# A change to a kernel

A Trainium2 kernel in raw Bass. Each change is traced through the code before it is run; then its result is given, and at the end why.

## The inputs

From the reference program:

~~~python
kernel_name = 'mk_decoder_preln_d1_seqx_r4_b4bb73'
~~~

The reference program's inputs, by name, type and shape:

~~~text
x: float32 [4, 512, 256]
ctx_1024: float32 [4, 512, 256]
L0_attn_w_qkv: float32 [768, 256]
L0_attn_w_proj: float32 [256, 256]
L0_attn_b_proj: float32 [256]
L0_attn_rel_bias_table: float32 [32, 16]
L0_xattn_igate_kernel: float32 [768, 4]
L0_xattn_igate_bias: float32 [4]
L0_xattn_fgate_kernel: float32 [768, 4]
L0_xattn_fgate_bias: float32 [4]
L0_xattn_rms_scale: float32 [64]
L0_ffn_Wq: float32 [256, 256]
L0_ffn_bq: float32 [256]
L0_ffn_Wk: float32 [256, 256]
L0_ffn_bk: float32 [256]
L0_ffn_Wv: float32 [256, 256]
L0_ffn_bv: float32 [256]
L0_ffn_Wo: float32 [256, 256]
L0_ffn_bo: float32 [256]
L0_ffn_Wg: float32 [256, 8]
L0_ffn_bg: float32 [8]
L0_ffn_W1: float32 [8, 256, 1024]
L0_ffn_b1: float32 [8, 1024]
L0_ffn_W2: float32 [8, 1024, 256]
L0_ffn_b2: float32 [8, 256]
~~~

## The kernel

This version passes the check below. Parts that the changes do not touch are left out, as marked.

~~~python
from contextlib import ExitStack
import numpy as np
import concourse.bass as bass
from concourse import mybir
ALU = mybir.AluOpType
ACT = mybir.ActivationFunctionType
AX = mybir.AxisListType
F32 = mybir.dt.float32
F32R = mybir.dt.float32r
P = 128
BATCH, SEQ, CH = 4, 512, 256
TOKENS = BATCH * SEQ
TT = SEQ // P
CT = CH // P
HEADS, HD = 16, 16
GROUP = 4
GROUPS = HEADS // GROUP
UNITS = HEADS * TT
VW = 32
STRIP = SEQ + (TT - 1) * P
XH, XD = 4, 64
TRI = sum(SEQ - P * j for j in range(TT))
EXPERTS, HID = 8, 1024
HT = HID // P
BUCKETS, MAX_DISTANCE = 32, 128
LN_EPS, GATE_EPS, RMS_EPS = 1e-5, 1e-6, 1e-6
# ... lines 27 to 33 stand in the diff
def tiles_reversed(bank):
    return bass.AP(tensor=bank.tensor, offset=bank.offset + P - 1, ap=[list(bank.ap[0]), [P, TT], [-1, P]])
class Signal:
    def __init__(self, sem, per):
        self.sem, self.per = sem, per
    def wait(self, eng, turn, count):
        eng.wait_ge(self.sem, turn * self.per + count)
def build_layer(nc, x, ctx_in, w_qkv_t, w_proj_t, b_proj, rel_table, onehot, tri_mask,
# ... lines 42 to 48 left out
    with ExitStack() as whole:
        ps = whole.enter_context(nc.psum_tensor("ps", [P, 8, 512], F32))
        ident = whole.enter_context(nc.sbuf_tensor("ident", [P, P], F32))
# ... lines 52 to 61 left out
def attention_part(nc, ps, ident, x, w_qkv_t, w_proj_t, b_proj, rel_table, onehot, bias_dram, qk_dram, x2_dram):
    sems = []
    with ExitStack() as ctx:
        def sb(name, shape, dt=F32):
            return ctx.enter_context(nc.sbuf_tensor(name, shape, dt))
        def signal(name, per=1):
            sems.append(nc.alloc_semaphore(name))
            return Signal(sems[-1], per)
        strip = sb("strip", [P, HEADS, STRIP])
        w_qkv = sb("w_qkv", [P, CT, 3 * CH])
# ... lines 72 to 75 left out
        x_in = sb("x_in", [P, TT, CH])
        x2 = sb("x2", [P, TT, CH])
        xn = sb("xn", [P, TT, CH])
        xnT = sb("xnT", [P, CT, SEQ])
        att = sb("att", [P, TT, CH])
        attT = sb("attT", [P, CT, SEQ])
        stats = sb("stats", [P, TT, 6])
        mv = sb("mv", [P, TT, 2])
        rstd = sb("rstd", [P, 2, TT])
        qk_hi = sb("qk_hi", [P, 2, SEQ], F32R)
        qk_lo = sb("qk_lo", [P, 2, SEQ], F32R)
        q_stack = sb("q_stack", [P, 2, GROUP, SEQ], F32R)
        k_stack = sb("k_stack", [P, 2, GROUP, SEQ], F32R)
        values = sb("values", [P, TT, HEADS, VW])
        biased = sb("biased", [P, 4, SEQ])
        row_max = sb("row_max", [P, 4])
# ... lines 92 to 97 stand in the diff
        bias_line = signal("bias_line")
        bias_stored = signal("bias_stored")
        strip_loaded = signal("strip_loaded")
        stack_zero = signal("stack_zero")
        tick = signal("tick")
        x_loaded = signal("x_loaded", 16)
        x_biased = signal("x_biased", 1)
        x2_stored = signal("x2_stored", 16)
        ln_stats = signal("ln_stats", TT)
        ln_mv = signal("ln_mv", TT)
        ln_rstd = signal("ln_rstd", 2)
        ln_out = signal("ln_out", TT)
        xT_ps = signal("xT_ps", CT)
        xT_done = signal("xT_done", CT)
# ... lines 112 to 132 left out
        block = ctx.enter_context(nc.Block())
        first = GROUP * TT + T_LAG - 1
# ... lines 135 to 145 stand in the diff
            for step in range(AHEAD):
                at_step(0, step, True, False)
            with fori(0, BATCH - 1) as b:
                for step in range(AHEAD, END):
                    if step >= UNITS:
                        at_step(b + 1, step - UNITS, False, False)
# ... lines 152 to 164 stand in the diff
                sp.dma_start(to, of).then_inc(setup_loads.sem, 16)
# ... lines 166 to 175 stand in the diff
                for i, half in enumerate((qk_hi, qk_lo)):
                    sp.dma_start(qk_dram[b, m % 2, i, (m // 2) * P:(m // 2 + 1) * P, :], half[:, m % 2, :].bitcast(F32)) \
                        .then_inc(qk_stored[m // 2].sem, 16)
            def load_stacks(b, g):
                qk_stored[g // 2].wait(sp, b, 64)
                sp.sem_inc(tick.sem, 1)
                for which, stack, parts in ((0, q_stack, (0, 0, 1)), (1, k_stack, (0, 1, 0))):
                    for i, part in enumerate(parts):
# ... lines 184 to 186 left out
            def store_x2(b):
                x2_done.wait(sp, b, TT)
                sp.sem_inc(tick.sem, 1)
                sp.dma_start(x2_dram[b].rearrange("t p c -> p t c"), x2[:]).then_inc(x2_stored.sem, 16)
            def entry(b, first, last):
                scored.wait(sp, b, GROUP * TT)
                sp.sem_inc(tick.sem, 1)
# ... lines 194 to 196 left out
                if not last:
                    x_biased.wait(sp, b, 1)
                    sp.sem_inc(tick.sem, 1)
                    sp.dma_start(x_in[:], x[b + 1].rearrange("(t p) c -> p t c", p=P)).then_inc(x_loaded.sem, 16)
                scored.wait(sp, b, GROUP * TT * 2)
                sp.sem_inc(tick.sem, 1)
                load_stacks(b, 3)
                if not last:
                    for g in (0, 1):
                        store_halves(b + 1, 2 * g)
                        store_halves(b + 1, 2 * g + 1)
# ... lines 208 to 218 stand in the diff
            with sp.Fori(1, BATCH - 1) as b:
                entry(b, False, False)
# ... lines 221 to 224 left out
        def _(pool):
            pool.memset(ident[:], 0.0).then_inc(setup_pool.sem, 1)
            pool.memset(flip[:], 0.0).then_inc(setup_pool.sem, 1)
            pool.wait_ge(setup_pool.sem, 2)
            pool.affine_select(out=ident[:], in_=ident[:], compare_op=ALU.not_equal, fill=1.0, base=0,
                               pattern=[[-1, P]], channel_multiplier=1).then_inc(setup_pool.sem, 1)
            pool.affine_select(out=flip[:], in_=flip[:], compare_op=ALU.not_equal, fill=1.0, base=-(P - 1),
                               pattern=[[1, P]], channel_multiplier=1).then_inc(setup_pool.sem, 1)
            pool.memset(eps[:], LN_EPS).then_inc(setup_pool.sem, 1)
# ... lines 234 to 240 stand in the diff
                    if u == X_UNIT:
                        x_loaded.wait(pool, b, 16)
                        ln_out.wait(pool, b, TT)
                        x2_stored.wait(pool, b, 16)
                        pool.sem_inc(tick.sem, 1)
                        pool.tensor_tensor(x2[:], x_in[:], b_row[:].unsqueeze(1).to_broadcast([P, TT, CH]), ALU.add) \
                            .then_inc(x_biased.sem, 1)
                    maxed.wait(pool, b, u + 1)
                    pool.sem_inc(tick.sem, 1)
                    pool.tensor_scalar(biased[:, u % 4, :], biased[:, u % 4, :], -1.0, row_max[:, u % 4:u % 4 + 1],
                                       ALU.mult, ALU.add).then_inc(shifted.sem, 1)
        @block.scalar
        def _(act):
            def rstd_of(b):
                ln_mv.wait(act, b, TT)
                act.activation(rstd[:, 0, :], mv[:, :, 1], ACT.Ln, bias=eps[:, 0:1]).then_inc(ln_rstd.sem, 1)
                ln_rstd.wait(act, b, 1)
                act.activation(rstd[:, 1, :], rstd[:, 0, :], ACT.Exp, scale=-0.5).then_inc(ln_rstd.sem, 1)
# ... lines 259 to 269 stand in the diff
                if step % 2 == (T_LAG + 1) % 2 and 0 <= pair < UNITS // 2:
                    h, t = pair // 2, 2 * (pair % 2)
# ... lines 272 to 278 left out
                        .then_inc(exped.sem, 1)
                if step == ATT_T_STEP + FOLLOW:
# ... lines 281 to 322 stand in the diff
                if i == 0:
                    lo_done.wait(pe, b, 4)
                else:
                    v_done.wait(pe, b, i)
                for t in (2 * i, 2 * i + 1):
                    for c in range(CT):
                        mm = pe.matmul(ps[:, FRONT_BANK, (t % 2) * CH:(t % 2 + 1) * CH], xnT[:, c, t * P:(t + 1) * P],
                                       w_qkv[:, c, 2 * CH:3 * CH], start=(c == 0), stop=(c == CT - 1))
                mm.then_inc(v_ps.sem, 1)
            def at_step(b, step, first, last):
                if step < UNITS:
# ... lines 334 to 339 left out
                    pe.matmul(ps[:, SCORE_BANKS[step % 2], :], q_stack[:, g % 2, h % GROUP, t * P:(t + 1) * P],
                              k_stack[:, g % 2, h % GROUP, :], start=True, stop=True).then_inc(scored.sem, 1)
# ... lines 342 to 383 left out
                if step == PROJ_STEP:
                    attT_done.wait(pe, b, CT)
                    for t in range(TT):
                        for c in range(CT):
                            mm = pe.matmul(ps[:, (FRONT_BANK, OUT_BANK)[t // 2], (t % 2) * CH:(t % 2 + 1) * CH],
# ... lines 389 to 392 left out
                if not last:
                    if step in XT_STEP:
                        turn_x(b + 1, XT_STEP.index(step))
# ... lines 396 to 424 stand in the diff
            def copy_values(b, i, first):
                v_ps.wait(dve, b, i + 1)
                if not first:
                    av_done.wait(dve, b, 0)
                dve.tensor_copy(values[:, 2 * i:2 * i + 2, :, 0:HD],
                                ps[:, FRONT_BANK, :].rearrange("p (t h d) -> p t h d", t=2, h=HEADS)) \
                    .then_inc(v_done.sem, 1)
            def at_step(b, step, first, last):
                if step < UNITS:
                    h, t = step // TT, step % TT
                    scored.wait(dve, b, step + 1)
                    if t == 0:
                        dve.wait_ge(strip_loaded.sem, 16 * (h + 1))
                    if step >= 4 or not first:
                        turned.wait(dve, b, step - 3)
                    dve.sem_inc(tick.sem, 1)
                    at = (TT - 1 - t) * P
                    dve.tensor_tensor_reduce(out=biased[:, step % 4, :], in0=ps[:, SCORE_BANKS[step % 2], :],
                                             in1=strip[:, h, at:at + SEQ], scale=1.0, scalar=LOWEST,
                                             op0=ALU.add, op1=ALU.max, accum_out=row_max[:, step % 4:step % 4 + 1]) \
                        .then_inc(maxed.sem, 1)
                if step - FOLLOW in out_copy_step:
                    g = out_copy_step[step - FOLLOW]
                    av_done.wait(dve, b, g + 1)
                    dve.tensor_copy(out_t[:], ps[:, OUT_BANK, :]).then_inc(out_copied.sem, 1)
                if step - FOLLOW in ot_step:
# ... lines 451 to 455 left out
                    dve.tensor_tensor(
                        att[:, :, g * GROUP * HD:(g + 1) * GROUP * HD].rearrange("p t (h d) -> p t h d", h=GROUP),
                        turned_out[:, :, :, 0:HD],
                        r_sum[:].unsqueeze(3).to_broadcast([P, TT, GROUP, HD]), ALU.mult).then_inc(att_done.sem, 1)
                if step - FOLLOW in V_STEP:
                    copy_values(b, V_STEP.index(step - FOLLOW), first)
                if step == ATT_T_STEP + FOLLOW:
                    attT_ps.wait(dve, b, 2)
                    dve.tensor_copy(attT[:, 1, :], ps[:, OUT_BANK, :]).then_inc(attT_done.sem, 1)
                if step - FOLLOW in (PROJ_STEP, PROJ_STEP + 1):
                    i = step - FOLLOW - PROJ_STEP
                    x_biased.wait(dve, b, 1)
                    proj_ps.wait(dve, b, i + 1)
                    dve.tensor_tensor(x2[:, 2 * i:2 * i + 2, :],
# ... lines 470 to 490 stand in the diff
    nc.all_engine_barrier()
class MixingEntry:
# ... lines 493 to 496 left out
        self.bank = [4 * i + k for k in range(4)]
        self.x_in = sb(f"m_x_in{i}", [P, TT, CH])
        self.x3 = sb(f"x3_{i}", [P, TT, CH])
        self.xn = sb(f"m_xn{i}", [P, TT, CH])
        self.xnT = sb(f"m_xnT{i}", [P, CT, SEQ])
# ... lines 502 to 506 left out
        self.stats = sb(f"m_stats{i}", [P, TT, 6])
        self.mv = sb(f"m_mv{i}", [P, TT, 2])
        self.rstd = sb(f"m_rstd{i}", [P, 2, TT])
# ... lines 510 to 536 left out
        self.ln_stats = sig("m_ln_stats", 2 * TT)
        self.ln_mv = sig("m_ln_mv", 2 * TT)
        self.ln_rstd = sig("m_ln_rstd", 2 * 2)
        self.ln_out = sig("m_ln_out", 2 * TT)
        self.ctxT_ps = sig("ctxT_ps", CT)
        self.ctxT_done = sig("ctxT_done", CT)
        self.xT_ps = sig("m_xT_ps", 2 * CT)
        self.xT_done = sig("m_xT_done", 2 * CT)
# ... lines 545 to 590 left out
        self.gateT_done = sig("gateT_done", 1)
        self.stored = sig("m_stored", 16 * 2)
# ... lines 593 to 599 stand in the diff
        def sb(name, shape, dt=F32):
            return ctx.enter_context(nc.sbuf_tensor(name, shape, dt))
        def signal(name, per=1):
            return Signal(sems.enter_context(nc.semaphore(name)), per)
        w_ffn = sb("w_ffn", [P, 4, CT, CH])
        w_gate = sb("w_gate", [P, CT, EXPERTS])
        gate_raw = sb("gate_raw", [P, 3, CT, 2 * XH])
        gate_w = sb("gate_w", [P, 2, CT, F_ROW + XH])
# ... lines 608 to 614 left out
        bg_row, rms_row = small[:, 0:EXPERTS], small[:, EXPERTS:EXPERTS + XD]
        gate_cols = ((0, slice(0, XH)), (XH, slice(F_ROW, F_ROW + XH)))
# ... lines 617 to 623 stand in the diff
        def _(sp):
            def load_x(s, pair):
                sp.dma_start(s.x_in[:], x2_dram[pair * 2 + s.i].rearrange("t p c -> p t c")).then_inc(s.x_loaded.sem, 16)
# ... lines 627 to 634 left out
            def turn(pair, last):
                for s in halves:
                    if not last:
                        s.ctxT_ps.wait(sp, pair, CT)
                        sp.sem_inc(tick.sem, 1)
                        load_ctx(s, pair + 1)
                for s in halves:
                    s.line_steps.wait(sp, pair, 3)
                    sp.sem_inc(tick.sem, 1)
                    sp.dma_start(r_dram[pair * 2 + s.i], s.lines[0:XH, 2, :]).then_inc(s.r_stored.sem, 16)
                for s in halves:
                    s.r_stored.wait(sp, pair, 16)
                    sp.sem_inc(tick.sem, 1)
                    sp.dma_start(s.r_bc, r_dram[pair * 2 + s.i].rearrange("h n -> (h n)").partition_broadcast(P)
                                 .rearrange("p (h n) -> p h n", h=XH)).then_inc(s.r_loaded.sem, 16)
                if not last:
                    for s in halves:
                        s.lin_oT_ps.wait(sp, pair, XH)
                        sp.sem_inc(tick.sem, 1)
                        load_values(s, pair + 1)
                    for s in halves:
                        s.x3_steps.wait(sp, pair, 3)
                        sp.sem_inc(tick.sem, 1)
                        load_x(s, pair + 1)
                for s in halves:
                    s.base_done.wait(sp, pair, 2)
                    sp.sem_inc(tick.sem, 1)
                    sp.dma_start(base_dram[pair * 2 + s.i].rearrange("t p c -> p t c"), s.base).then_inc(s.stored.sem, 16)
                for s in halves:
                    s.gateT_done.wait(sp, pair, 2)
                    sp.sem_inc(tick.sem, 1)
# ... lines 666 to 677 stand in the diff
            loads += [(gate_col[at, :], gate_bias[col:col + XH, :]) for col, at in gate_cols]
            loads += [(w_ffn[:, i], w.rearrange("(c p) n -> p c n", p=P)) for i, w in enumerate((wq, wk, wv, wo))]
            assert len(loads) == SETUP_LOADS
            for to, of in loads:
                sp.dma_start(to, of).then_inc(setup_loads.sem, 16)
            for s in halves:
                sp.sem_inc(s.stored.sem, 32)
# ... lines 685 to 692 left out
            for s in halves:
                sp.wait_ge(s.stored.sem, 32 * (PAIRS + 1))
        @block.gpsimd
        def _(pool):
            pool.memset(eps[:, 0:1], LN_EPS).then_inc(setup_pool.sem, 1)
            pool.memset(eps[:, 1:2], RMS_EPS).then_inc(setup_pool.sem, 1)
            pool.memset(zeros[:], 0.0).then_inc(setup_pool.sem, 1)
# ... lines 700 to 706 stand in the diff
                    pool.tensor_tensor(s.xf0_bo, s.xn[:], rows[:, 1:2, :].to_broadcast([P, TT, CH]), ALU.add) \
                        .then_inc(s.xf0_biased.sem, 1)
                for s in halves:
                    s.xf_done.wait(pool, pair, TT)
                    pool.tensor_tensor(s.base, s.x3[:], s.xn[:], ALU.add).then_inc(s.base_done.sem, 1)
        @block.scalar
        def _(act):
            def rstd_of(s, pair, phase):
                s.ln_mv.wait(act, pair, TT * (phase + 1))
                act.activation(s.rstd[:, 0, :], s.mv[:, :, 1], ACT.Ln, bias=eps[:, 0:1]).then_inc(s.ln_rstd.sem, 1)
                s.ln_rstd.wait(act, pair, 2 * phase + 1)
                act.activation(s.rstd[:, 1, :], s.rstd[:, 0, :], ACT.Exp, scale=-0.5).then_inc(s.ln_rstd.sem, 1)
            def copy_oT(s, pair, h):
                s.lin_oT_ps.wait(act, pair, h + 1)
                if h >= 1:
# ... lines 722 to 728 stand in the diff
                    act.activation(s.ctxT[:, c, :], ps[:, s.bank[c], :], ACT.Copy).then_inc(s.ctxT_done.sem, 1)
            def x_copy(s, pair, phase):
                s.xT_ps.wait(act, pair, CT * phase + 1)
                act.activation(s.xnT[:, 0, :], ps[:, s.bank[2 - 2 * phase], :], ACT.Copy).then_inc(s.xT_done.sem, 1)
# ... lines 733 to 740 left out
            def decays(s, pair, h):
# ... lines 742 to 745 left out
                for j in range(TT):
                    bias = s.tiny[:, 8, j * XH + h:j * XH + h + 1]
                    at = tri_at[j]
# ... lines 749 to 772 left out
            def probs_copies(s, pair):
                for t in range(0, TT, 2):
                    s.pT_ps.wait(act, pair, t + 1)
                    act.activation(s.pT[:, :, t * P:(t + 1) * P], ps[:, s.bank[t], :].rearrange("p (k q) -> p k q", k=TT),
                                   ACT.Copy).then_inc(s.pT_done.sem, 1)
            def a_copy(s, pair):
                s.a_ps.wait(act, pair, 1)
                act.activation(s.aT[:, 0, :], ps[:, s.bank[0], :], ACT.Copy).then_inc(s.a_done.sem, 1)
            def xf_copies(s, pair):
                for c in range(CT):
                    s.xfT_ps.wait(act, pair, c + 1)
                    act.activation(s.xnT[:, c, :], ps[:, s.bank[c], :], ACT.Copy).then_inc(s.xfT_done.sem, 1)
# ... lines 785 to 832 left out
        def _(pe):
# ... lines 834 to 838 left out
            def lin_scores(s, pair, n):
# ... lines 840 to 843 left out
                pe.matmul(ps[:, s.bank[n % 2], 0:SEQ - P * j], s.ctxT[rows_of, h // 2, j * P:(j + 1) * P],
                          s.xnT[rows_of, h // 2, j * P:SEQ], start=True, stop=True).then_inc(s.lin_ps.sem, 1)
# ... lines 846 to 854 left out
            def turn_output(s, pair, h):
# ... lines 856 to 858 left out
                for t in range(TT):
                    mm = pe.transpose(ps[:, s.bank[3], t * (XD + 1):(t + 1) * (XD + 1)],
                                      s.lin_oT[0:XD + 1, t * P:(t + 1) * P], ident[0:XD + 1, 0:XD + 1])
                mm.then_inc(s.lin_out_ps.sem, 1)
# ... lines 863 to 868 stand in the diff
                                       start=(i == 0 and c == 0), stop=(i == 1 and c == CT - 1))
                mm.then_inc(s.gates_ps.sem, 1)
            def columns(s, pair):
                s.expm_done.wait(pe, pair, 1)
                for i, line in enumerate((1, 3)):
# ... lines 874 to 889 left out
            def turn_x(s, pair):
                s.ln_out.wait(pe, pair, 2 * TT)
                turn_rows(s.xn, s.bank[0:2], s.xT_ps)
            def qk_products(s, pair):
                s.xT_done.wait(pe, pair, 2 * CT)
                for i in range(2):
                    for c in range(CT):
                        bank = s.bank[2 + c] if i == 0 else s.bank[c]
                        for cc in range(CT):
                            mm = pe.matmul(ps[:, bank, :], w_ffn[:, i, cc, c * P:(c + 1) * P], s.xnT[:, cc, :],
                                           start=(cc == 0), stop=(cc == CT - 1))
                        mm.then_inc(s.qk_ps.sem, 1)
# ... lines 902 to 944 left out
            def logits(s, pair):
                s.xfT_done.wait(pe, pair, CT)
                for t in range(TT):
                    for c in range(CT):
                        mm = pe.matmul(ps[:, s.bank[2], t * EXPERTS:(t + 1) * EXPERTS], s.xnT[:, c, t * P:(t + 1) * P],
                                       w_gate[:, c, :], start=(c == 0), stop=(c == CT - 1))
                mm.then_inc(s.logit_ps.sem, 1)
            def turn_gates(s, pair):
                s.soft_steps.wait(pe, pair, 6)
                exps = s.tiny[:, 2:4, :].rearrange("p a b -> p (a b)").rearrange("p (t e) -> p t e", t=TT)
                for t in range(TT):
# ... lines 956 to 964 stand in the diff
                    s.ctx_loaded.wait(pe, pair, 16)
                    turn_rows(s.ctx_rows, s.bank[0:2], s.ctxT_ps)
                for s in halves:
                    s.ln_out.wait(pe, pair, TT)
                    s.gateT_done.wait(pe, pair, 1)
                    turn_rows(s.xn, s.bank[2:4], s.xT_ps)
                for s in halves:
                    gates(s, pair)
                for s in halves:
                    lin_scores(s, pair, 0)
                for s in halves:
# ... lines 976 to 981 stand in the diff
                scores(a, pair)
                turn_probs(a, pair)
                turn_x(b, pair)
                qk_products(b, pair)
# ... lines 986 to 999 left out
        def _(dve):
            def row_statistics(s, pair, phase, src):
                for t in range(TT):
                    dve.bn_stats(s.stats[:, t, :], src[:, t, :]).then_inc(s.ln_stats.sem, 1)
                for t in range(TT):
                    s.ln_stats.wait(dve, pair, TT * phase + t + 1)
                    dve.sem_inc(tick.sem, 1)
                    dve.bn_aggr(s.mv[:, t, :], s.stats[:, t, :]).then_inc(s.ln_mv.sem, 1)
            def normalise(s, pair, phase, src):
                s.ln_rstd.wait(dve, pair, 2 * phase + 2)
                for t in range(TT):
                    dve.tensor_scalar(s.xn[:, t, :], src[:, t, :], s.mv[:, t, 0:1], s.rstd[:, 1, t:t + 1],
                                      ALU.subtract, ALU.mult).then_inc(s.ln_out.sem, 1)
# ... lines 1013 to 1016 left out
            def x_copy(s, pair, phase):
                s.xT_ps.wait(dve, pair, CT * phase + 2)
                dve.tensor_copy(s.xnT[:, 1, :], ps[:, s.bank[3 - 2 * phase], :]).then_inc(s.xT_done.sem, 1)
            def gate_inputs(s, pair):
                s.gates_ps.wait(dve, pair, 1)
                s.stored.wait(dve, pair, 32)
                dve.tensor_scalar(s.lines[0:XH, 1, :], ps[F_ROW:F_ROW + XH, s.bank[1], :],
                                  gate_col[F_ROW:F_ROW + XH, 0:1], None, ALU.add).then_inc(s.gate_steps.sem, 1)
# ... lines 1025 to 1028 left out
            def gate_lines(s, pair):
# ... lines 1030 to 1034 left out
                dve.tensor_tensor_scan(s.lines[0:XH, 0, :], s.lines[0:XH, 3, :], zeros[0:XH, :], 0.0,
                                       ALU.add, ALU.add).then_inc(s.line_steps.sem, 1)
# ... lines 1037 to 1056 left out
            def weights(s, pair, h, j):
# ... lines 1058 to 1060 left out
                part = s.decay[:, h, tri_at[j]:tri_at[j] + width]
                dve.scalar_tensor_tensor(out=part, in0=ps[:, s.bank[n % 2], 0:width], scalar=XD ** -0.5,
                                         in1=part, op0=ALU.mult, op1=ALU.mult).then_inc(s.lin_weights.sem, 1)
            def divide(s, pair):
# ... lines 1065 to 1074 left out
                dve.tensor_tensor(s.lin_h, s.lin_out[:, :, :, 0:XD],
                                  s.tiny[:, 7, :].rearrange("p (t h) -> p t h", t=TT).unsqueeze(3)
                                  .to_broadcast([P, TT, XH, XD]), ALU.mult).then_inc(s.lin_steps.sem, 1)
# ... lines 1078 to 1081 left out
            def scale_heads(s, pair):
                s.lin_rs.wait(dve, pair, 2)
                heads_of = s.lin_h.rearrange("p t h d -> p (t h) d")
                dve.tensor_tensor(heads_of, heads_of, s.tiny[:, 13, :].unsqueeze(2).to_broadcast([P, TT * XH, XD]),
                                  ALU.mult).then_inc(s.x3_steps.sem, 1)
# ... lines 1087 to 1100 left out
            def v_copies(s, pair):
                for i in range(TT // 2):
                    s.v_ps.wait(dve, pair, i + 1)
                    dve.tensor_tensor(s.v[:, 2 * i:2 * i + 2, :], ps[:, s.bank[2 + i], :].rearrange("p (t c) -> p t c", t=2),
                                      rows[:, 0:1, :].to_broadcast([P, 2, CH]), ALU.add).then_inc(s.v_done.sem, 1)
# ... lines 1106 to 1122 left out
            def xf_rows(s, pair):
                s.xf0_biased.wait(dve, pair, 1)
                s.sum_done.wait(dve, pair, 1)
                for t in range(TT):
                    s.wo_ps.wait(dve, pair, t + 1)
                    dve.scalar_tensor_tensor(out=s.xn[:, t, :],
                                             in0=ps[:, s.bank[2 + t // 2], (t % 2) * CH:(t % 2 + 1) * CH],
                                             scalar=s.tiny[:, 14, 12 + t:13 + t], in1=s.xf0_bo[:, t, :],
                                             op0=ALU.mult, op1=ALU.add).then_inc(s.xf_done.sem, 1)
            def xf_halves(s, pair):
                at = bass.ds((pair * 2 + s.i) * SEQ, SEQ)
                for c in range(CT):
                    s.xfT_done.wait(dve, pair, c + 1)
                    dve.tensor_copy(x_half[:, 0, c, at], s.xnT[:, c, :]).then_inc(s.xf_hi_done.sem, 1)
                    s.xf_hi_done.wait(dve, pair, c + 1)
                    dve.tensor_tensor(x_half[:, 1, c, at], s.xnT[:, c, :], x_half[:, 0, c, at].bitcast(F32),
                                      ALU.subtract).then_inc(s.xf_lo_done.sem, 1)
            def gate_logits(s, pair):
# ... lines 1141 to 1148 left out
                dve.tensor_tensor(logits, logits, s.tiny[:, 4, 0:TT].unsqueeze(2).to_broadcast([P, TT, EXPERTS]),
                                  ALU.subtract).then_inc(s.soft_steps.sem, 1)
            def gate_softmax(s, pair):
                exps = s.tiny[:, 2:4, :].rearrange("p a b -> p (a b)").rearrange("p (t e) -> p t e", t=TT)
                s.soft_exp.wait(dve, pair, 1)
                dve.tensor_reduce(s.tiny[:, 5, 0:TT], exps, AX.X, ALU.add).then_inc(s.soft_steps.sem, 1)
# ... lines 1155 to 1157 left out
                dve.tensor_tensor(exps, exps, s.tiny[:, 6, 0:TT].unsqueeze(2).to_broadcast([P, TT, EXPERTS]),
                                  ALU.mult).then_inc(s.soft_steps.sem, 1)
            def gates_copy(s, pair):
                s.gateT_ps.wait(dve, pair, 1)
                dve.tensor_copy(s.gate_t[0:EXPERTS, :], ps[0:EXPERTS, s.bank[3], :]).then_inc(s.gateT_done.sem, 1)
# ... lines 1163 to 1176 stand in the diff
                for s in halves:
                    s.x_loaded.wait(dve, pair, 16)
                    row_statistics(s, pair, 0, s.x_in)
                for s in halves:
                    s.base_done.wait(dve, pair, 1)
# ... lines 1182 to 1187 stand in the diff
                    gate_lines(s, pair)
                for s in halves:
                    columns(s, pair)
                for s in halves:
# ... lines 1192 to 1229 left out
def expert_part(nc, ps, ident, x_half, w_raw, raw_loaded, w1, b1, w2, b2, base_dram, gate_dram, out):
# ... lines 1231 to 1238 left out
    with ExitStack() as ctx:
        def sb(name, shape, dt=F32):
            return ctx.enter_context(nc.sbuf_tensor(name, shape, dt))
        def signal(name, per=1):
            return Signal(ctx.enter_context(nc.semaphore(name)), per)
# ... lines 1244 to 1256 left out
        tick = signal("e_tick")
# ... lines 1258 to 1272 left out
        def _(sp):
# ... lines 1274 to 1283 left out
            with sp.Fori(0, EXPERTS // 2 - 1) as pair:
                e = pair * 2
                for half in range(2):
                    y_added.wait(sp, e + half, 1)
                    sp.sem_inc(tick.sem, 1)
# ... lines 1289 to 1291 left out
                    sp.sem_inc(tick.sem, 1)
# ... lines 1293 to 1471 left out
~~~

## The check

Each version is built for the chip and then run in the instruction-level simulator with its race detector on. The run must end, and the outputs must be finite and agree with the reference within bounds. A version can fail by a data race, a semaphore race, a deadlock, NaN or inf, wrong values, a read of memory that it has not written, or a refusal by the build. The simulator fills memory that was never written with NaN and refuses most reads of bytes that still belong to an earlier tile. The race detector takes semaphore waits and drains, with what follows from them, as order. Queue order serves between TensorE's matmuls and transposes, except in the row-tile case below; on another engine it does not order a compute instruction's write after an earlier compute instruction's read, whatever the distance. It also counts as data races, when nothing orders them, two engines on one PSUM bank and 32-partition quadrant, reads included; two matmuls from different row tiles of one tiling mode into one bank and quadrant; and two Pool instructions in which different Q7 cores both read or both write the same 16 partitions, the cores being counted from each operand's start partition. A wait on an engine's compute instruction covers its earlier compute instructions. Most reads of SBUF or PSUM bytes last written under another tensor's name are refused, padding included.

## Change 1, to the kernel above

~~~diff
--- before.py
+++ after.py
@@ -27,7 +27,7 @@
 LOWEST = -3.0e38
 MASKED = 1.0e30
 T_LAG = 3
-AV_AT, OT_AT = 2, 9
+AV_AT, OT_AT = 3, 10
 SCORE_BANKS = (0, 1)
 TURN_BANKS = (3, 4, 5, 6)
 OUT_BANK, FRONT_BANK = 7, 2
@@ -92,6 +92,7 @@
         probs = sb("probs", [P, 2 * GROUP, TT, SEQ])
         out_t = sb("out_t", [P, SEQ])
         r_sum = sb("r_sum", [P, TT, GROUP])
+        table_loads = signal("table_loads")
         setup_loads = signal("setup_loads")
         setup_pool = signal("setup_pool")
         bias_ps = signal("bias_ps")
@@ -135,11 +136,11 @@
         av_step = {first + GROUP * TT * g + AV_AT + k: (g, k) for g in range(GROUPS) for k in range(TT)}
         ot_step = {first + GROUP * TT * g + OT_AT: g for g in range(GROUPS)}
         out_copy_step = {first + GROUP * TT * g + AV_AT + TT - 1: g for g in range(GROUPS)}
-        V_STEP = (8, 11)
-        LN_STEP, XT_STEP, QK_STEP = 29, (34, 38), (42, 46, 50, 54)
-        ATT_T_STEP, PROJ_STEP = UNITS + 14, UNITS + 17
+        V_STEP = (9, 12)
+        LN_STEP, XT_STEP, QK_STEP = 26, (36, 39), (43, 47, 51, 55)
+        ATT_T_STEP, PROJ_STEP = UNITS + 15, UNITS + 18
         FOLLOW = 1
-        END = UNITS + 21
+        END = UNITS + 22
         AHEAD = END - UNITS
         assert min(av_step) < AHEAD <= LN_STEP and max(ot_step) + FOLLOW < ATT_T_STEP
         def steps_of_entries(fori, at_step):
@@ -152,13 +153,14 @@
                     at_step(b, step, False, False)
             for step in range(AHEAD, END):
                 at_step(BATCH - 1, step, False, True)
-        def half_source(m):
-            bank = ps[:, FRONT_BANK, :]
+        START_BANKS = (3, 4, 5, 6)
+        def half_source(m, bank):
+            bank = ps[:, bank, :]
             return tiles_reversed(bank) if m % 2 == 0 else bank.rearrange("p (t q) -> p t q", t=TT)
         @block.sync
         def _(sp):
-            sp.dma_start(biased[0:BUCKETS, 0, 0:HEADS], rel_table).then_inc(setup_loads.sem, 16)
-            sp.dma_start(biased[0:BUCKETS, 1:3, :], onehot).then_inc(setup_loads.sem, 16)
+            sp.dma_start(biased[0:BUCKETS, 0, 0:HEADS], rel_table).then_inc(table_loads.sem, 16)
+            sp.dma_start(biased[0:BUCKETS, 1:3, :], onehot).then_inc(table_loads.sem, 16)
             sp.dma_start(x_in[:], x[0].rearrange("(t p) c -> p t c", p=P)).then_inc(x_loaded.sem, 16)
             for to, of in ((w_qkv[:], w_qkv_t.rearrange("(c p) n -> p c n", p=P)),
                            (w_proj[:], w_proj_t.rearrange("(c p) n -> p c n", p=P)), (b_row[:], b_proj)):
@@ -166,10 +168,6 @@
             sp.wait_ge(bias_line.sem, 1)
             sp.dma_start(bias_dram.ap(), probs[0:HEADS, 0, 0:2, :].rearrange("p a n -> p (a n)")) \
                 .then_inc(bias_stored.sem, 16)
-            sp.wait_ge(bias_stored.sem, 16)
-            def load_strip(h):
-                sp.dma_start(strip[:, h, :], bass.AP(tensor=bias_dram, offset=h * 2 * SEQ,
-                                                     ap=[[1, P], [1, STRIP]])).then_inc(strip_loaded.sem, 16)
             def store_halves(b, m):
                 lo_done.wait(sp, b, m + 1)
                 sp.sem_inc(tick.sem, 1)
@@ -208,11 +206,9 @@
                         scored.wait(sp, b, GROUP * TT * (g + 3))
                         sp.sem_inc(tick.sem, 1)
                         load_stacks(b + 1, g)
-            for h in range(HEADS):
-                load_strip(h)
-            for m in range(4):
-                store_halves(0, m)
             for g in (0, 1):
+                store_halves(0, 2 * g)
+                store_halves(0, 2 * g + 1)
                 load_stacks(0, g)
             sp.sem_inc(x2_stored.sem, 16)
             entry(0, True, False)
@@ -234,7 +230,9 @@
             pool.memset(values[:], 0.0).then_inc(setup_pool.sem, 1)
             pool.wait_ge(setup_pool.sem, 6)
             pool.memset(values[:, :, :, HD:HD + 1], 1.0).then_inc(setup_pool.sem, 1)
-            pool.wait_ge(setup_loads.sem, 16 * 5)
+            for stack in (q_stack, k_stack):
+                pool.memset(stack[:].bitcast(F32), 0.0).then_inc(stack_zero.sem, 1)
+            pool.wait_ge(setup_loads.sem, 16 * 3)
             X_UNIT = 22
             with pool.Fori(0, BATCH) as b:
                 for u in range(UNITS):
@@ -259,11 +257,11 @@
             def copy_xT(b, c):
                 xT_ps.wait(act, b, c + 1)
                 act.activation(xnT[:, c, :], ps[:, FRONT_BANK, :], ACT.Copy).then_inc(xT_done.sem, 1)
-            def high_half(b, m):
+            def high_half(b, m, bank=FRONT_BANK):
                 qk_ps.wait(act, b, m + 1)
                 if m >= 2:
                     qk_stored[0].wait(act, b, 64)
-                act.activation(qk_hi[:, m % 2, :].rearrange("p (t q) -> p t q", t=TT), half_source(m), ACT.Copy,
+                act.activation(qk_hi[:, m % 2, :].rearrange("p (t q) -> p t q", t=TT), half_source(m, bank), ACT.Copy,
                                scale=HD ** -0.5 if m % 2 == 0 else 1.0).then_inc(hi_done.sem, 1)
             def at_step(b, step, first, last):
                 pair = (step - T_LAG - 1) // 2
@@ -281,42 +279,47 @@
                     attT_ps.wait(act, b, 1)
                     act.activation(attT[:, 0, :], ps[:, FRONT_BANK, :], ACT.Copy).then_inc(attT_done.sem, 1)
                 if not last:
-                    if step == LN_STEP + FOLLOW:
+                    if step == LN_STEP + TT + FOLLOW:
                         rstd_of(b + 1)
                     if step - FOLLOW in XT_STEP:
                         copy_xT(b + 1, XT_STEP.index(step - FOLLOW))
                     if step - FOLLOW in QK_STEP:
                         high_half(b + 1, QK_STEP.index(step - FOLLOW))
+            def load_strip(h):
+                act.dma_start(strip[:, h, :], bass.AP(tensor=bias_dram, offset=h * 2 * SEQ,
+                                                     ap=[[1, P], [1, STRIP]])).then_inc(strip_loaded.sem, 16)
             act.wait_ge(setup_pool.sem, 7)
             rstd_of(0)
-            for c in range(CT):
-                copy_xT(0, c)
+            copy_xT(0, 0)
+            act.wait_ge(bias_stored.sem, 16)
+            for h in range(HEADS):
+                load_strip(h)
             for m in range(4):
-                high_half(0, m)
+                high_half(0, m, START_BANKS[m])
             steps_of_entries(act.Fori, at_step)
         @block.tensor
         def _(pe):
             pe.wait_ge(setup_pool.sem, 7)
-            pe.wait_ge(setup_loads.sem, 16 * 5)
+            pe.wait_ge(table_loads.sem, 16 * 2)
             for i in range(2):
                 pe.matmul(ps[0:HEADS, i, :], biased[0:BUCKETS, 0, 0:HEADS], biased[0:BUCKETS, 1 + i, :],
                           start=True, stop=True).then_inc(bias_ps.sem, 1)
             pe.wait_ge(stack_zero.sem, 2)
-            def turn_x(b, c):
+            def turn_x(b, c, bank=FRONT_BANK):
                 ln_out.wait(pe, b, TT)
-                if c >= 1:
+                if c >= 1 and bank == FRONT_BANK:
                     xT_done.wait(pe, b, c)
                 for t in range(TT):
-                    mm = pe.transpose(ps[:, FRONT_BANK, t * P:(t + 1) * P], xn[:, t, c * P:(c + 1) * P], ident[:])
+                    mm = pe.transpose(ps[:, bank, t * P:(t + 1) * P], xn[:, t, c * P:(c + 1) * P], ident[:])
                 mm.then_inc(xT_ps.sem, 1)
-            def qk_products(b, m):
+            def qk_products(b, m, bank=FRONT_BANK):
                 if m == 0:
                     xT_done.wait(pe, b, CT)
-                else:
+                elif bank == FRONT_BANK:
                     lo_done.wait(pe, b, m)
                 col = (m % 2) * CH + (m // 2) * P
                 for c in range(CT):
-                    mm = pe.matmul(ps[:, FRONT_BANK, :], w_qkv[:, c, col:col + P], xnT[:, c, :],
+                    mm = pe.matmul(ps[:, bank, :], w_qkv[:, c, col:col + P], xnT[:, c, :],
                                    start=(c == 0), stop=(c == CT - 1))
                 mm.then_inc(qk_ps.sem, 1)
             def v_products(b, i):
@@ -396,29 +399,29 @@
                     if step in QK_STEP:
                         qk_products(b + 1, QK_STEP.index(step))
             for c in range(CT):
-                turn_x(0, c)
+                turn_x(0, c, (FRONT_BANK, OUT_BANK)[c])
+            pe.wait_ge(setup_loads.sem, 16 * 3)
             for m in range(4):
-                qk_products(0, m)
+                qk_products(0, m, START_BANKS[m])
             steps_of_entries(pe.Fori, at_step)
         @block.vector
         def _(dve):
-            def normalise(b, part):
-                if part == 0:
+            def statistics(b, t):
+                if t == 0:
                     x_loaded.wait(dve, b, 16)
-                    for t in range(TT):
-                        dve.bn_stats(stats[:, t, :], x_in[:, t, :]).then_inc(ln_stats.sem, 1)
-                    for t in range(TT):
-                        ln_stats.wait(dve, b, t + 1)
-                        dve.sem_inc(tick.sem, 1)
-                        dve.bn_aggr(mv[:, t, :], stats[:, t, :]).then_inc(ln_mv.sem, 1)
-                else:
-                    ln_rstd.wait(dve, b, 2)
-                    for t in range(TT):
-                        dve.tensor_scalar(xn[:, t, :], x_in[:, t, :], mv[:, t, 0:1], rstd[:, 1, t:t + 1],
-                                          ALU.subtract, ALU.mult).then_inc(ln_out.sem, 1)
-            def low_half(b, m):
+                if t < TT:
+                    dve.bn_stats(stats[:, t, :], x_in[:, t, :]).then_inc(ln_stats.sem, 1)
+                if t >= 1:
+                    ln_stats.wait(dve, b, t)
+                    dve.sem_inc(tick.sem, 1)
+                    dve.bn_aggr(mv[:, t - 1, :], stats[:, t - 1, :]).then_inc(ln_mv.sem, 1)
+            def normalise(b, t):
+                ln_rstd.wait(dve, b, 2)
+                dve.tensor_scalar(xn[:, t, :], x_in[:, t, :], mv[:, t, 0:1], rstd[:, 1, t:t + 1],
+                                  ALU.subtract, ALU.mult).then_inc(ln_out.sem, 1)
+            def low_half(b, m, bank=FRONT_BANK):
                 hi_done.wait(dve, b, m + 1)
-                dve.scalar_tensor_tensor(out=qk_lo[:, m % 2, :].rearrange("p (t q) -> p t q", t=TT), in0=half_source(m),
+                dve.scalar_tensor_tensor(out=qk_lo[:, m % 2, :].rearrange("p (t q) -> p t q", t=TT), in0=half_source(m, bank),
                                          scalar=HD ** -0.5 if m % 2 == 0 else 1.0,
                                          in1=qk_hi[:, m % 2, :].bitcast(F32).rearrange("p (t q) -> p t q", t=TT),
                                          op0=ALU.mult, op1=ALU.subtract).then_inc(lo_done.sem, 1)
@@ -470,21 +473,22 @@
                                       ps[:, (FRONT_BANK, OUT_BANK)[i], :].rearrange("p (t c) -> p t c", t=2),
                                       x2[:, 2 * i:2 * i + 2, :], ALU.add).then_inc(x2_done.sem, 2)
                 if not last:
-                    if step == LN_STEP:
-                        normalise(b + 1, 0)
-                    if step == LN_STEP + 2:
-                        normalise(b + 1, 1)
+                    if LN_STEP <= step <= LN_STEP + TT:
+                        statistics(b + 1, step - LN_STEP)
+                    if 0 < step - LN_STEP - TT - 1 <= TT:
+                        normalise(b + 1, step - LN_STEP - TT - 2)
                     if step - FOLLOW in QK_STEP:
                         low_half(b + 1, QK_STEP.index(step - FOLLOW))
-            for stack in (q_stack, k_stack):
-                dve.memset(stack[:].bitcast(F32), 0.0).then_inc(stack_zero.sem, 1)
+            for t in range(TT + 1):
+                statistics(0, t)
             dve.wait_ge(bias_ps.sem, 2)
             dve.tensor_copy(probs[0:HEADS, 0, 0:2, :], ps[0:HEADS, 0:2, :]).then_inc(bias_line.sem, 1)
-            dve.wait_ge(setup_pool.sem, 7)
-            normalise(0, 0)
-            normalise(0, 1)
+            for t in range(TT):
+                normalise(0, t)
+            xT_ps.wait(dve, 0, 2)
+            dve.tensor_copy(xnT[:, 1, :], ps[:, OUT_BANK, :]).then_inc(xT_done.sem, 1)
             for m in range(4):
-                low_half(0, m)
+                low_half(0, m, START_BANKS[m])
             dve.wait_ge(bias_stored.sem, 16)
             steps_of_entries(dve.Fori, at_step)
     nc.clear_and_free_semaphores(sems)
@@ -593,7 +597,7 @@
 def mixing_part(nc, sems, ps, ident, x_half, w_raw, raw_loaded, ctx_in, tri_mask, g_q, g_k, g_v, gate_bias, rms_scale,
                 wq, bq, wk, bk, wv, bv, wo, bo, wg, bg, w1, w2, x2_dram, r_dram, base_dram, gate_dram):
     PAIRS = BATCH // 2
-    SETUP_LOADS = 17
+    SETUP_LOADS = 14
     F_ROW = 32
     tri_at = [sum(SEQ - P * i for i in range(j)) for j in range(TT)]
     with ExitStack() as ctx:
@@ -617,7 +621,9 @@
         halves = [MixingEntry(sb, signal, i) for i in range(2)]
         setup_loads = signal("m_setup_loads")
         setup_pool = signal("m_setup_pool")
-        setup_dve = signal("m_setup_dve")
+        gate_loads = signal("gate_loads")
+        gate_w_done = signal("gate_w_done")
+        rms_done = signal("rms_done")
         tick = signal("m_tick")
         block = ctx.enter_context(nc.Block())
         @block.sync
@@ -666,12 +672,12 @@
                     sp.dma_start(gate_dram.rearrange("e (b n) -> e b n", b=BATCH)[:, pair * 2 + s.i, :],
                                  s.gate_t[0:EXPERTS, :]).then_inc(s.stored.sem, 16)
             for s in halves:
+                load_x(s, 0)
+            for s in halves:
                 load_ctx(s, 0)
-            for s in halves:
-                load_x(s, 0)
+            for i, w in enumerate((g_q, g_k, g_v)):
+                sp.dma_start(gate_raw[:, i], w.rearrange("(c p) n -> p c n", p=P)).then_inc(gate_loads.sem, 16)
             loads = [
-                (gate_raw[:, i], w.rearrange("(c p) n -> p c n", p=P)) for i, w in enumerate((g_q, g_k, g_v))]
-            loads += [
                 (tri[:], tri_mask), (bg_row, bg), (rms_row, rms_scale),
                 (b_qk[:, 0, :], bq), (b_qk[:, 1, :], bk), (rows[:, 0, :], bv), (rows[:, 1, :], bo),
                 (w_gate[:], wg.rearrange("(c p) n -> p c n", p=P))]
@@ -700,7 +706,14 @@
             pool.memset(gate_w[:], 0.0).then_inc(setup_pool.sem, 1)
             for s in halves:
                 pool.memset(s.lin_v[:, :, :, XD:XD + 1], 1.0).then_inc(setup_pool.sem, 1)
+            pool.wait_ge(setup_pool.sem, 6)
+            pool.wait_ge(gate_loads.sem, 16 * 3)
+            for col, at in gate_cols:
+                pool.tensor_copy(gate_w[:, 0, :, at], gate_raw[:, 0, :, col:col + XH]).then_inc(gate_w_done.sem, 1)
+                pool.tensor_tensor(gate_w[:, 1, :, at], gate_raw[:, 1, :, col:col + XH],
+                                   gate_raw[:, 2, :, col:col + XH], ALU.add).then_inc(gate_w_done.sem, 1)
             pool.wait_ge(setup_loads.sem, 16 * SETUP_LOADS)
+            pool.tensor_scalar(rms_row, rms_row, 1.0, None, ALU.add).then_inc(rms_done.sem, 1)
             with pool.Fori(0, PAIRS) as pair:
                 for s in halves:
                     s.ln_out.wait(pool, pair, 2 * TT)
@@ -722,7 +735,6 @@
                     s.lin_out_ps.wait(act, pair, h)
                 act.activation(s.lin_oT[0:XD + 1, :], ps[0:XD + 1, s.bank[2], :], ACT.Copy).then_inc(s.lin_oT_done.sem, 1)
             act.wait_ge(setup_pool.sem, 6)
-            act.wait_ge(setup_loads.sem, 16 * SETUP_LOADS)
             def context_copies(s, pair):
                 for c in range(CT):
                     s.ctxT_ps.wait(act, pair, c + 1)
@@ -863,6 +875,7 @@
             def gates(s, pair):
                 s.ctxT_done.wait(pe, pair, CT)
                 s.xT_done.wait(pe, pair, CT)
+                pe.wait_ge(gate_w_done.sem, 4)
                 for i, rhs in enumerate((s.xnT, s.ctxT)):
                     for c in range(CT):
                         mm = pe.matmul(ps[0:F_ROW + XH, s.bank[1], :], gate_w[:, i, c, :], rhs[:, c, :],
@@ -956,9 +969,6 @@
                     mm = pe.matmul(ps[0:EXPERTS, s.bank[3], t * P:(t + 1) * P], exps[:, t, :], ident[:],
                                    start=True, stop=True)
                 mm.then_inc(s.gateT_ps.sem, 1)
-            pe.wait_ge(setup_pool.sem, 6)
-            pe.wait_ge(setup_loads.sem, 16 * SETUP_LOADS)
-            pe.wait_ge(setup_dve.sem, 5)
             a, b = halves
             with pe.Fori(0, PAIRS) as pair:
                 for s in halves:
@@ -976,6 +986,7 @@
                     columns(s, pair)
                 for s in halves:
                     mlstm(s, pair)
+                pe.wait_ge(setup_loads.sem, 16 * SETUP_LOADS)
                 turn_x(a, pair)
                 qk_products(a, pair)
                 v_products(a, pair)
@@ -1163,14 +1174,6 @@
             for s in halves:
                 dve.sem_inc(s.gateT_done.sem, 1)
                 dve.sem_inc(s.base_done.sem, 1)
-            dve.wait_ge(setup_loads.sem, 16 * SETUP_LOADS)
-            dve.tensor_scalar(rms_row, rms_row, 1.0, None, ALU.add).then_inc(setup_dve.sem, 1)
-            dve.wait_ge(setup_pool.sem, 6)
-            for col, at in gate_cols:
-                dve.tensor_copy(gate_w[:, 0, :, at], gate_raw[:, 0, :, col:col + XH]).then_inc(setup_dve.sem, 1)
-                dve.tensor_tensor(gate_w[:, 1, :, at], gate_raw[:, 1, :, col:col + XH], gate_raw[:, 2, :, col:col + XH],
-                                  ALU.add).then_inc(setup_dve.sem, 1)
-            dve.wait_ge(setup_dve.sem, 1)
             a, b = halves
             for_a = {(0, 3): divide, (1, 1): sum_squares, (2, 1): scale_heads, (2, 3): add_heads}
             with dve.Fori(0, PAIRS) as pair:
@@ -1182,6 +1185,9 @@
                     normalise(s, pair, 0, s.x_in)
                 for s in halves:
                     x_copy(s, pair, 0)
+                dve.wait_ge(setup_loads.sem, 16 * SETUP_LOADS)
+                dve.wait_ge(setup_pool.sem, 6)
+                dve.wait_ge(rms_done.sem, 1)
                 for s in halves:
                     gate_inputs(s, pair)
                 for s in halves:
~~~

### Trace

1. Hunks in order.
- Constants: `AV_AT, OT_AT` become 3, 10.
- New semaphore `table_loads`.
- Step tables: V 9/12, LN 26, XT 36/39, QK 43/47/51/55, ATT UNITS+15, PROJ UNITS+18, END UNITS+22.
- `half_source` takes a bank, and `START_BANKS` is (3,4,5,6).
- SP: the two table DMAs count on `table_loads`; strip loads leave SP; initial stores and stack loads are interleaved.
- Pool: zeroes `q_stack`/`k_stack`; waits for 3 setup loads.
- ACT: `rstd_of` at LN_STEP+TT+1, strip DMAs on its queue, only `copy_xT(0, 0)`, start banks in `high_half`.
- PE: bank parameters, and a later `setup_loads` wait.
- DVE: `statistics` and `normalise` split per tile; startup copy of `xnT[:, 1]` from bank 7.
- Mixing: SETUP_LOADS 14; `gate_loads`, `gate_w_done`, `rms_done`; `gate_w` and `rms_row` made on Pool; ACT, PE and DVE waits removed or moved.

2. Step constants. `first` = 16+3-1 = 18. `av_step` is 21..24 for g=0 and 69..72 for g=3. `ot_step` is 28, 44, 60, 76, and `out_copy_step` ends at 72. AHEAD = 22. The assert reads 21 < 22 <= 26 and 77 < 79, which holds. The last DVE work is PROJ_STEP+1+FOLLOW = 84, below END = 86.

3. Does bank 7 or bank 2 gain an overlap between entries? The projection runs on PE at 82, and DVE reads at 83 and 84, which are steps 19 and 20 of the next entry. The first AV of that entry is 21. The V products sit at 9 and 12 with copies at 10 and 13, and the attention transposes are at 15. AV, OT, V, ATT, PROJ and QK all move by one, so their relative order is unchanged. Of the steps on these two banks, XT alone moves differently: 36 and 39, with copies at 37 and 40. The next bank 2 use is QK at 43, and `xT_done.wait(pe, b, CT)` guards it. The neighbouring OT steps, 28 and 44, are outside that range. The guards of AV and OT on PE are left out, but the shift keeps their positions.

4. Are values overwritten too early? The last AV of an entry is at 72, step 8 of the next. V is at 9 on PE, and `copy_values` waits `av_done.wait(dve, b, 0)`, which is all four groups of the earlier entry. Closed.

5. Layer norm in the loop. Statistics run at 26..30. At t=0 only `bn_stats`; at t=1 `bn_stats` of tile 1, wait 4b+1, `bn_aggr` of tile 0; at t=4 only wait 4b+4 and `bn_aggr` of tile 3. Totals are 4 and 4, matching TT. ACT takes `rstd_of` at step 31. `normalise` runs for 0 < step-31 <= 4, so 32..35 with t = step-32 = 0..3. PE turns at 36. Counts agree.

6. Can `bn_stats` of entry b+1 overwrite `stats` still being read? The reader is `bn_aggr` of b. ACT waited `ln_mv` TT, and DVE waited `ln_rstd` 2 in `normalise`, so the write follows. The later `mv` write against `normalise`'s reads is ordered by `ln_out`, PE, and then DVE waits on PE. No race.

7. Does DVE at 26 deadlock on `x_loaded`? The load needs `x_biased(b)`, made by Pool at u=22. Pool needs maxed 22 first, then `x2_stored`. The store of the previous entry needs DVE step 20. None of the printed waits needs a DVE step past 26: SP has only `scored` 16 before it. Lines 194 to 196 are left out, unchanged. This is a stall at most.

8. Startup dependency walk. SP issues tables, x, weights, then waits `bias_line`. DVE does statistics (x loaded), waits `bias_ps` 2. PE needs `setup_pool` 7 and `table_loads` 32, both free. Pool's count is 2+2+1+1+1 = 7, then `stack_zero` 2 with no wait. DVE makes `bias_line`, then normalises after ACT's `rstd_of(0)`. PE turns both tiles, ACT copies tile 0, then waits `bias_stored`, issued by SP after `bias_line`. No cycle.

9. Stacks: could Pool's memset race with SP's stack DMA? PE waits `stack_zero` 2 before `turn_x`, and the DMA follows through `xT_ps`, `xT_done`, `qk_ps`, `hi_done`, `lo_done`, `qk_stored`. Ordered.

10. `xT_done` now has two incrementers at turn 0. PE skips the c=1 wait because the bank is 7, and waits only for 2, which needs both. ACT's third increment follows `xT_ps` of turn 1, after PE's wait. No ambiguous count.

11. Start banks. PE writes 3,4,5,6 without waits between them. ACT reads bank 3+m; DVE reads the same bank only after `hi_done` m+1. The next user should be the probability transposes in `TURN_BANKS`, whose PE lines are left out. They consume Pool's `shifted`, which follows DVE's `maxed`, issued after every `low_half`; a wait on an engine's compute instruction covers its earlier compute ones. ACT's reads precede `low_half` by `hi_done`. Ordered. `bank.offset` carries the bank into `tiles_reversed`, which already worked at nonzero bank 2.

12. `qk_hi` reuse: ACT at m=2 waits `qk_stored[0]` 64. SP stores m=0 and m=1, two DMAs of 16 each, before loading group 0, giving 64. Then m=2,3. No cycle.

13. Strip loads: 16 DMAs on ACT's queue share `strip_loaded`, and DVE waits 16*(h+1). The Trainium skill page on DMA warns that intermediate counts of a shared semaphore can be filled by a later DMA. Is that new? The same 16 DMAs shared the same semaphore on one HWDGE queue before and were accepted by this check; the skill makes ACT's path the same HWDGE kind. A risk on silicon, though the detector's treatment is left as a residue. The read of `bias_dram` is behind `bias_stored` 16, and so are ACT's later `probs` writes.

14. Setup loads in attention: 3 DMAs remain, 48. PE waits before using `w_qkv`, Pool before `b_row`. DVE dropped `setup_pool` 7: `values` is written only after `v_ps`, which follows PE's own wait for 7.

15. Mixing counts: 8 in the list, 2 for `gate_col`, 4 for `w_ffn`, so 14. `gate_loads` 3 DMAs, 48. `setup_pool` 6 is eps twice, zeros, `gate_w`, two `lin_v`. `gate_w_done` is 2x2 = 4, and PE waits 4 before its first `gate_w` read. Pool waits `setup_pool` 6 before overwriting the zeros. All operands are SBUF starting at partition 0, legal for Pool.

16. Removed mixing waits. DVE waits loads, pool and `rms_done` before `gate_inputs`, the first `gate_col` reader; earlier DVE work uses x, statistics and PSUM. ACT's early work reads eps (wait 6 kept) and PSUM; `decays` needs `s.tiny[:, 8]`, made downstream of DVE's wait. PE's transposes use `ident` from before; `w_ffn` is behind the moved wait. PE's `lin_v` ones are read after `lin_weights`, which comes from DVE past its wait. Parts of `mlstm` are left out.

17. Weighing: every printed dependency closes. The riskiest access is the reuse of banks 3 to 6, closed by `maxed` following `low_half`; next is the strip semaphore on ACT's queue. The forecast is that the version runs and passes.

Verdict before the run: it passes the check (chance of passing: 86 in 100).

### Result

The version failed with a semaphore race.

~~~text
SemaphoreRace: DVE (I-2578) waits for semaphore $106 strip_loaded >= 16, which can be met by Activation (I-740) (incremented it to 16) and also by Activation (I-755) (incremented it to 256): on hardware the wait may pass after either.
~~~

## Trying a fix

DVE's wait is `dve.wait_ge(strip_loaded.sem, 16 * (h + 1))` at h = 0. ACT's `load_strip` issues sixteen DMAs on that semaphore, so I-740 takes it to 16 and I-755 to 256. Each spreads over several DMA engines, so later strips' increments can fill the 16 before strip 0 has landed. Step 13 raised this and relied on the old SP queue. There `load_stacks` followed the strips, and DVE reaches its wait through `scored`, which likely ordered all strips before it. The line `act.dma_start(strip[:, h, :], ...` removes that order. A repair can make every wait count only its own strip. One semaphore per head does so and keeps the loads on ACT; a single wait for 256 would hold head 0 for all strips.

~~~diff
--- before.py
+++ after.py
@@ -99,5 +99,5 @@
         bias_line = signal("bias_line")
         bias_stored = signal("bias_stored")
-        strip_loaded = signal("strip_loaded")
+        strip_loaded = [signal(f"strip_loaded{h}") for h in range(HEADS)]
         stack_zero = signal("stack_zero")
         tick = signal("tick")
@@ -288,5 +288,5 @@
             def load_strip(h):
                 act.dma_start(strip[:, h, :], bass.AP(tensor=bias_dram, offset=h * 2 * SEQ,
-                                                     ap=[[1, P], [1, STRIP]])).then_inc(strip_loaded.sem, 16)
+                                                     ap=[[1, P], [1, STRIP]])).then_inc(strip_loaded[h].sem, 16)
             act.wait_ge(setup_pool.sem, 7)
             rstd_of(0)
@@ -438,5 +438,5 @@
                     scored.wait(dve, b, step + 1)
                     if t == 0:
-                        dve.wait_ge(strip_loaded.sem, 16 * (h + 1))
+                        dve.wait_ge(strip_loaded[h].sem, 16)
                     if step >= 4 or not first:
                         turned.wait(dve, b, step - 3)
~~~

Each strip semaphore receives one DMA's 16 and DVE waits for exactly 16 before the head's first read, so no other increment can meet the wait. Later entries repeat a satisfied wait. The patch adds fifteen semaphores; the attention part frees its own at the end, and the 256 on the core, of which some are reserved, should suffice, though the full count is not printed. A left-out use of `strip_loaded`, or a second fault hidden behind this one, remains the main risk. Chance of passing: 85 in 100.

The patched version passed the check.

The run confirms the per-head semaphores: each wait for 16 can be met only by that head's load. The check reports nothing else in this version, which was not run on a chip. The patch cures the fault and adds no further order. The strip loads stay on ACT's queue, and the price is fifteen more semaphores. That the old stack loads ordered the strips was the try's guess, since the scores' waits stand in left-out lines.

## Why change 1 failed

The check's rule decides: an increment that a wait did not count is safe when it is ordered after the wait, or after the increments that the wait counted. Behind DVE's first wait for a strip, the later loads' increments are ordered after neither. The packets of a DMA may be spread over several engines, and nothing is ordered across engines.

Before the change, SP issued the strips ahead of the stack loads in one queue, and DVE's first `scored.wait` follows those stack loads. The checker likely took all sixteen loads as complete by then; the lines that would show it are left out.

A chip could be harmed too (not run). The Trainium skill's page on DMA says engines finish independently, and in-flight DMAs sharing a semaphore can fill a count before the earlier data has landed. It also denies FIFO completion per issuing engine, so the old queue order by itself would be no guarantee there.

The trace in hindsight. Step 13 reached the place and let it go. It named the shared semaphore and the warning about filled counts, then rested on "were accepted by this check" and treated the two queues as equivalent because both are HWDGE. It never asked what had ordered the loads before DVE's wait. In the new code the chain to `scored` likely runs through SP's stack DMAs, while the strips sit on ACT's queue. ACT issues them before `high_half(0, m, START_BANKS[m])`, but issuing is not completion, and no printed wait covers them before DVE's first wait on the semaphore.

A first threshold far below the total, with no printed wait that orders the loads before it, showed the ambiguity; the numbers alone did not, since the old code had the same ones and passed. Step 17's "every printed dependency closes" does not hold for the strips, and it ranks the strip semaphore only second, below the bank reuse of step 11. The patched version keeps that bank reuse as it was and passes. The recounts of steps 2, 5, 12, 14 and 15 hold.

To carry over. When DMAs that share one semaphore move to another issuing queue, check each partial threshold: if later DMAs can be in flight at the wait, and their increments are ordered neither after the wait nor after the increments that it counts, the count does not name the one that landed, even if the same thresholds passed on the old queue.
